# A change to a kernel

A Trainium2 kernel in raw Bass. Each change is traced through the code before it is run; then its result is given, and at the end why.

## The inputs

From the reference program:

~~~python
kernel_name = 'mk_lm_tower_d2_tok_ids256_r4_a52c7a'
~~~

The reference program's inputs, by name, type and shape:

~~~text
x: int32 [16, 256]
L0_tok_emb: float32 [64, 128]
L0_tok_pos: float32 [8, 128]
L0_tok_lw1: float32 [128, 256]
L0_tok_lb1: float32 [256]
L0_tok_lw2: float32 [256, 128]
L0_tok_lb2: float32 [128]
L0_tok_lln_g: float32 [128]
L0_tok_lln_b: float32 [128]
L0_tok_pool_w: float32 [128, 128]
L0_tok_pool_b: float32 [128]
L0_tok_msg_w1: float32 [256, 128]
L0_tok_msg_b1: float32 [128]
L0_tok_msg_w2: float32 [128, 128]
L0_tok_msg_b2: float32 [128]
L0_tok_upd_w1: float32 [256, 128]
L0_tok_upd_b1: float32 [128]
L0_tok_upd_w2: float32 [128, 128]
L0_tok_upd_b2: float32 [128]
L0_tok_mln_g: float32 [128]
L0_tok_mln_b: float32 [128]
L0_tok_bc_w: float32 [128, 128]
L0_tok_bc_b: float32 [128]
L0_tok_fln_g: float32 [128]
L0_tok_fln_b: float32 [128]
L0_tok_head_w: float32 [128, 64]
L0_attn_in_W: float32 [128, 64]
L0_attn_in_b: float32 [128]
L0_attn_A_W: float32 [2, 128, 128]
L0_attn_B_W: float32 [2, 128, 128]
L0_attn_B_b: float32 [2, 128]
L0_attn_C_W: float32 [2, 128, 128]
L0_attn_C_b: float32 [2, 128]
L0_attn_D_W: float32 [2, 128, 128]
L0_attn_D_b: float32 [2, 128]
L0_attn_ln_w: float32 [2, 128]
L0_attn_ln_b: float32 [2, 128]
L0_attn_out_W: float32 [64, 128]
L0_attn_out_b: float32 [64]
L0_ffn_gate_w: float32 [64, 8]
L0_ffn_gate_b: float32 [8]
L0_ffn_w1: float32 [8, 64, 256]
L0_ffn_b1: float32 [8, 256]
L0_ffn_w2: float32 [8, 256, 64]
L0_ffn_b2: float32 [8, 64]
L1_attn_Wq: float32 [64, 64]
L1_attn_Wk: float32 [64, 64]
L1_attn_Wv: float32 [64, 64]
L1_attn_Wo: float32 [64, 64]
L1_ffn_gamma: float32 [64]
L1_ffn_beta: float32 [64]
L1_ffn_Wr: float32 [64, 8]
L1_ffn_br: float32 [8]
L1_ffn_W1: float32 [8, 64, 128]
L1_ffn_b1: float32 [8, 128]
L1_ffn_W2: float32 [8, 128, 64]
L1_ffn_b2: float32 [8, 64]
~~~

## The kernel

This version passes the check below. Parts that the changes do not touch are left out, as marked.

~~~python
from contextlib import ExitStack
import numpy as np
# ... lines 3 to 8 stand in the diff
ACT = mybir.ActivationFunctionType
AX = mybir.AxisListType
P = 128
ROWS, STEPS = 16, 256
VOCAB, CHUNK, DIM = 64, 8, 128
HID, MODEL = 128, 64
NCHUNK = STEPS // CHUNK
NCV = NCHUNK * ROWS
WINDOW, ROUNDS = 4, 3
PAIRS = CHUNK // 2
TILES = ROWS * STEPS // P
HALVES = STEPS // P
# ... lines 21 to 26 stand in the diff
FRONT = {}
RNN = {}
VEC = {}
HALF = {}
ROW = {}
def _columns(table, parts):
    at = 0
    for name, width in parts:
        table[name] = (at, at + width)
        at += width
    return at
N_FRONT = _columns(FRONT, [("ident", P), ("lw1", 2 * DIM), ("lw2", 2 * DIM), ("pool", DIM), ("msg_self", DIM),
                           ("msg_nbr", DIM), ("msg_w2T", DIM), ("upd_self", DIM), ("upd_agg", DIM),
                           ("upd_w2", DIM), ("bc_w", DIM), ("head", MODEL)])
N_RNN = _columns(RNN, [("A0", HID), ("A1", HID), ("B0", HID), ("B1", HID), ("C0", HID), ("C1", HID),
# ... lines 42 to 60 stand in the diff
        vecs = sb("vecs", [P, N_VEC])
        half_w = sb("half_w", [MODEL, N_HALF])
# ... lines 63 to 69 stand in the diff
        def F(name):
            return front_w[:, FRONT[name][0]:FRONT[name][1]]
        def R(name):
            return rnn_w[:, RNN[name][0]:RNN[name][1]]
        def V(name, n=P):
            return vecs[0:n, VEC[name][0]:VEC[name][1]]
        def H64(name):
            return half_w[:, HALF[name][0]:HALF[name][1]]
        def B(name, n=P):
# ... lines 79 to 96 stand in the diff
        chunk_bc = sb("chunk_bc", [P, NCV])
        w_agg = sb("w_agg", [P, DIM])
# ... lines 99 to 105 left out
        combsq = sb("combsq", [P, NCHUNK, P])
        stats = sb("stats", [P, PAIRS, 6])
        mv = sb("mv", [P, PAIRS, 2])
        small = [sb(f"small{n}", [P, TILES]) for n in range(4)]
        small_i = sb("small_i", [P, TILES], I32)
        hres = sb("hres", [P, TILES, MODEL])
# ... lines 112 to 118 stand in the diff
        hs = sb("hs", [P, 2, 2, P])
        x2T = sb("x2T", [P, 4, P])
# ... lines 121 to 125 left out
        glog = sb("glog", [P, TILES, EXPERTS])
        ga = sb("ga", [P, TILES, EXPERTS])
        gb = sb("gb", [P, TILES, EXPERTS])
        hot = sb("hot", [P, TILES, EXPERTS])
        hot2 = sb("hot2", [P, TILES, EXPERTS])
# ... lines 131 to 145 stand in the diff
            if name not in events:
                events[name] = ctx.enter_context(nc.semaphore(name))
            return events[name]
        block = ctx.enter_context(nc.Block())
        @block.sync
        def _(sp):
            sp.dma_start(tok_i[0:VOCAB, :], tok[0:1, :].to_broadcast([VOCAB, PAIRS * NCV])).then_inc(ev("front_in"), 16)
# ... lines 153 to 165 stand in the diff
                               hres[:, n, :]).then_inc(ev("stored"), 16)
            pool.wait_ge(ev("stored"), 16 * TILES)
            for h in range(HALVES):
# ... lines 169 to 174 stand in the diff
                return nc.tensor.matmul(o, l, r, start=start, stop=stop)
            pe.wait_ge(ev("weights_in"), 16)
# ... lines 177 to 179 left out
            mm(bank[1][:, 0:DIM], F("msg_w2T"), F("upd_agg"))
            mm(bank[1][:, 128:129], F("upd_agg"), V("msg_b2"))
            mm(bank[1][:, 192:256], flnb_rep[:, :], F("head"))
            mm(bank[1][0:MODEL, 256:320], H64("Wq"), H64("Wk"))
            mm(bank[1][0:MODEL, 320:384], H64("Wv"), H64("WoT")).then_inc(ev("products"), 1)
# ... lines 185 to 189 left out
            for m in range(2):
                mm(bank[2 + m][:, :], F("lw1")[:, m * P:(m + 1) * P], feat[:, :]).then_inc(ev("fc1"), 1)
            pe.wait_ge(ev("gelu2"), 2)
# ... lines 193 to 196 left out
            t.then_inc(ev("fc2"), 1)
            pe.wait_ge(ev("onehot"), 1)
# ... lines 199 to 203 left out
            mm(bank[6][:, :], F("pool"), feat[:, :]).then_inc(ev("pooled"), 1)
            for r in range(ROUNDS):
                pe.wait_ge(ev("chunk_h"), r + 1)
                mm(bank[0][:, :], F("msg_self"), chunk_h[:, :])
                mm(bank[1][:, :], F("msg_nbr"), chunk_h[:, :]).then_inc(ev("msg_mm"), 1)
                mm(bank[2][:, :], F("upd_self"), chunk_h[:, :], True, False)
                pe.wait_ge(ev("agg"), r + 1)
                mm(bank[2][:, :], w_agg[:, :], agg[:, :], False, True).then_inc(ev("upd_mm"), 1)
# ... lines 212 to 224 left out
            mm(bank[1][:, :], bcb_c[:, :], ones[0:1, :], False, True).then_inc(ev("bc_mm"), 1)
            for c in range(CHUNK):
# ... lines 227 to 229 left out
                mm(bank[2 + c % 4][:, :], tablen[q, k, :], onehot[q, k, :]).then_inc(ev("comb_mm"), 1)
            pe.wait_ge(ev("combsq"), CHUNK)
# ... lines 232 to 237 left out
            def turn():
                for g in range(TILES // 4):
                    n = turned[0]
                    if n >= 4:
                        pe.wait_ge(ev("turn_copied"), n - 3)
                    for j in range(4):
                        t = nc.tensor.transpose(bank[n % 4][0:MODEL, j * P:(j + 1) * P],
                                                unorm[:, 4 * g + j, :], ident)
                    t.then_inc(ev("turned"), 1)
                    turned[0] += 1
            pe.wait_ge(ev("unorm"), 1)
            turn()
            for g in range(TILES // 4):
                pe.wait_ge(ev("turn_copied"), g + 1)
                if g >= 4:
                    pe.wait_ge(ev("x1T"), g - 3)
                mm(bank[4 + g % 4][:, :], H64("in_W"), uT[0:MODEL, g * 512:(g + 1) * 512]).then_inc(ev("x1_mm"), 1)
            pe.wait_ge(ev("x1T"), TILES // 4)
# ... lines 256 to 270 left out
            def block_out(l, k, x):
# ... lines 272 to 277 left out
                mm(bank[4 + l][:, 0:HID], x, skip_w[:, l, :], False, True).then_inc(ev(f"pre{l}_mm"), 1)
            inputs_into(0, 0, x1T[:, 0:P])
            for p in range(TILES + 4):
                first, second = p < TILES, 2 <= p < TILES + 2
                for c in range(CHUNK):
# ... lines 283 to 294 left out
                    if c == 2 and 4 <= p <= TILES + 3:
                        pe.wait_ge(ev("x3T"), p - 3)
                        mm(bank[7][:, P:P + MODEL], x3T[:, (p - 4) % 2, :], R("out")).then_inc(ev("out_mm"), 1)
                if 1 <= p <= TILES:
                    pe.wait_ge(ev("xhat0"), p)
                    nc.tensor.transpose(bank[6][:, 0:P], xhat[:, 0, :], ident).then_inc(ev("xhat0_T"), 1)
                if 3 <= p <= TILES + 2:
# ... lines 302 to 304 left out
                    nc.tensor.transpose(bank[7][:, 0:P], xhat[:, 1, :], ident).then_inc(ev("xhat1_T"), 1)
                if 1 <= p <= TILES:
                    pe.wait_ge(ev("x2T"), p)
# ... lines 308 to 341 stand in the diff
                m.then_inc(ev("gate_mm"), 1)
# ... lines 343 to 356 stand in the diff
                pe.wait_ge(ev("turn_copied"), 16 + g + 1)
                if g >= 2:
                    pe.wait_ge(ev("gT"), g - 1)
                mm(bank[4 + g % 2][0:MODEL, :], qk_w[:, :], uT[0:MODEL, g * 512:(g + 1) * 512]
                   ).then_inc(ev("g_mm"), 1)
            pe.wait_ge(ev("gT"), TILES // 4)
            def tokens(h, b):
                return slice((h * ROWS + b) * P, (h * ROWS + b + 1) * P)
# ... lines 365 to 372 left out
            def context(b):
# ... lines 374 to 377 left out
                mm(y[:, 0:MODEL], attnT[:, b % 2, 0, :], vmix[:, b % 2, 0, :])
                mm(y[:, MODEL:2 * MODEL], attnT[:, b % 2, 1, :], vmix[:, b % 2, 0, :], True, False)
                mm(y[:, MODEL:2 * MODEL], attnT[:, b % 2, 2, :], vmix[:, b % 2, 1, :], False, True
                   ).then_inc(ev("ctx_mm"), 1)
            scores(0)
            for b in range(ROWS):
                if b + 1 < ROWS:
# ... lines 385 to 395 stand in the diff
            act.dma_start(emb_sb[0:VOCAB, :], emb).then_inc(ev("emb_in"), 16)
            act.dma_start(emb_sb[VOCAB:P, :], emb).then_inc(ev("emb_in"), 16)
            for q in range(2):
                act.dma_start(pos_sb[VOCAB * q:VOCAB * (q + 1), :, :].rearrange("p k d -> p (k d)"),
                              pos[q:q + 1, :].to_broadcast([VOCAB, PAIRS * DIM])).then_inc(ev("emb_in"), 16)
            act.dma_start(half_w[:, :], half).then_inc(ev("half_in"), 16)
# ... lines 402 to 408 stand in the diff
            act.wait_ge(ev("front_in"), 64)
            for m in range(2):
                act.wait_ge(ev("fc1"), m + 1)
                fn(gelu2[:, m, :], bank[2 + m][:, :], ACT.Gelu, bias=V(f"lb1_{m}")).then_inc(ev("gelu2"), 1)
            for r in range(ROUNDS):
                for d in range(WINDOW + 1):
                    w = slice(d * ROWS, NCV)
# ... lines 416 to 420 left out
                    fn(o, act_in[:, d % 2, w], ACT.Gelu, bias=V("msg_b1")).then_inc(ev("msg_act"), 1)
                act.wait_ge(ev("upd_mm"), r + 1)
                fn(upd_in[:, :], bank[2][:, :], ACT.Gelu, bias=b_agg[:, :]).then_inc(ev("upd_act"), 1)
            for c in range(CHUNK):
                act.wait_ge(ev("comb"), c + 1)
                fn(combsq[:, :, c * ROWS:(c + 1) * ROWS], comb[:, :, c, :], ACT.Square).then_inc(ev("combsq"), 1)
            copied = [0]
            def copy_turned(**kw):
                for g in range(TILES // 4):
                    n = copied[0]
                    act.wait_ge(ev("turned"), n + 1)
                    fn(uT[0:MODEL, g * 512:(g + 1) * 512], bank[n % 4][0:MODEL, :], ACT.Identity, **kw
                       ).then_inc(ev("turn_copied"), 1)
                    copied[0] += 1
            copy_turned()
            for g in range(TILES // 4):
                act.wait_ge(ev("x1_mm"), g + 1)
                fn(x1T[:, g * 512:(g + 1) * 512], bank[4 + g % 4][:, :], ACT.Identity, bias=V("in_b")
                   ).then_inc(ev("x1T"), 1)
            for p in range(TILES + 2):
                for c in range(CHUNK):
                    for l, k in ((0, p), (1, p - 2)):
                        if not 0 <= k < TILES:
                            continue
                        col = slice(c * ROWS, (c + 1) * ROWS)
                        act.wait_ge(ev(f"preact{l}"), k * CHUNK + c + 1)
                        if k >= 2 and c == 0:
# ... lines 448 to 473 stand in the diff
            def rsqrt(y, x, t, yi):
                ts(yi, x.bitcast(I32), 1, None, ALU.logical_shift_right)
                dve.drain()
                ts(y.bitcast(I32), yi, -1.0, RSQRT_SEED, ALU.mult, ALU.add)
                for _ in range(3):
                    dve.drain()
                    tt(t, y, y, ALU.mult)
# ... lines 481 to 483 left out
                    last = stt(y, t, 1.5, y, ALU.add, ALU.mult)
                dve.drain()
                return last
            def per_tile(x, n=TILES, d=MODEL):
                return x.unsqueeze(2).to_broadcast([P, n, d])
            def per_feature(x, n, d):
                return x.unsqueeze(1).to_broadcast([P, n, d])
            def norm4(src, dst):
# ... lines 492 to 497 left out
                ts(small[1][:, 0:PAIRS], mv[:, :, 1], EPS, None, ALU.add)
                dve.drain()
                rsqrt(small[0][:, 0:PAIRS], small[1][:, 0:PAIRS], small[2][:, 0:PAIRS], small_i[:, 0:PAIRS])
                for k in range(PAIRS):
                    last = ts(dst[:, k, :], src[:, k, :], mv[:, k, 0:1], small[0][:, k:k + 1],
                              ALU.subtract, ALU.mult)
# ... lines 504 to 510 stand in the diff
            dve.drain()
            dve.wait_ge(ev("emb_in"), 64)
            tt(table[:, :, :], pos_sb[:, :, :], per_feature(emb_sb[:, :], PAIRS, DIM), ALU.add)
# ... lines 514 to 516 left out
            ts(flnb_rep[:, :], ones[:, 0:P], V("fln_b"), None, ALU.mult).then_inc(ev("flnb_rep"), 1)
            ts(onehot[:, :, :].rearrange("p k n -> p (k n)"), tok_i[:, :], V("vocab"), None, ALU.is_equal
               ).then_inc(ev("onehot"), 1)
            dve.wait_ge(ev("table_T"), 1)
            ts(feat[:, :], bank[0][:, :], V("lln_g"), V("lln_b"), ALU.mult, ALU.add).then_inc(ev("feat"), 1)
# ... lines 522 to 537 left out
            for l in range(2):
                tt(cd_b[:, l, :], B(f"C_b{l}"), B(f"D_b{l}"), ALU.add)
                last = tt(skip_w[:, l, :], R(f"D{l}"), ident, ALU.add)
            last.then_inc(ev("skip_w"), 1)
# ... lines 542 to 544 left out
            dve.wait_ge(ev("fc2"), 1)
# ... lines 546 to 555 left out
            ts(feat[:, :], bank[5][:, :], 1.0 / CHUNK, None, ALU.mult).then_inc(ev("chunk_mean"), 1)
            dve.wait_ge(ev("pooled"), 1)
            ts(chunk_h[:, :], bank[6][:, :], V("pool_b"), None, ALU.add).then_inc(ev("chunk_h"), 1)
            for r in range(ROUNDS):
# ... lines 560 to 580 left out
                tt(agg[:, :], agg[:, :], inv_cnt[:, :], ALU.mult).then_inc(ev("agg"), 1)
# ... lines 582 to 586 left out
                norm4(raw, act_in[:, 1, :].rearrange("p (k d) -> p k d", k=PAIRS)).then_inc(ev("h_norm"), 1)
# ... lines 588 to 608 left out
            def norm(h, twice=False):
# ... lines 610 to 624 left out
                if twice:
                    tt(small[3][:, :], small[3][:, :], small[0][:, :], ALU.mult)
                    dve.drain()
                    tt(small[3][:, :], small[3][:, :], small[0][:, :], ALU.mult)
                    dve.drain()
                    ts(small[1][:, :], small[3][:, :], EPS, None, ALU.add)
                    dve.drain()
                    nc.vector.tensor_copy(small[3][:, :], small[0][:, :])
                    dve.drain()
# ... lines 634 to 640 stand in the diff
                ls = slice(layers[0][0], layers[-1][0] + 1) if layers else None
                for l, k in layers:
                    dve.wait_ge(ev(f"pre{l}_mm"), k + 1)
                    tt(pre[:, l, :], bank[4 + l][:, 0:HID], cd_b[:, l, :], ALU.add).then_inc(ev(f"pre{l}_used"), 1)
                if layers:
# ... lines 646 to 655 left out
                    for l, k in layers:
                        ts(xhat[:, l, :], pre[:, l, :], rmv[:, l, 0:1], small[0][:, l:l + 1],
                           ALU.subtract, ALU.mult).then_inc(ev(f"xhat{l}"), 1)
                if 4 <= p:
# ... lines 660 to 662 left out
                    tt(hres[:, p - 4, :], hres[:, p - 4, :], usq[:, p - 4, :], ALU.add).then_inc(ev("h_out"), 1)
                for l, k in layers:
                    dve.wait_ge(ev(f"xhat{l}_T"), k + 1)
                    o = x2T[:, k % 4, :] if l == 0 else x3T[:, k % 2, :]
                    ts(o, bank[6 + l][:, 0:P], V(f"ln_w{l}"), V(f"ln_b{l}"), ALU.mult, ALU.add
                       ).then_inc(ev(f"x{l + 2}T"), 1)
                dve.drain()
            def first_of(src, dst):
                tt(dst, src, per_feature(B("down"), TILES, EXPERTS), ALU.mult)
                dve.drain()
                nc.vector.tensor_reduce(small[3][:, :], dst, AX.X, ALU.max)
                dve.drain()
                tt(dst, dst, per_tile(small[3][:, :], TILES, EXPERTS), ALU.is_equal)
            def gate_logits(bias, n):
                dve.wait_ge(ev("gate_mm"), n)
                tt(glog[:, :, :], bank[7][:, 0:TILES * EXPERTS].rearrange("p (t e) -> p t e", e=EXPERTS),
                   per_feature(bias, TILES, EXPERTS), ALU.add)
                dve.drain()
# ... lines 681 to 715 stand in the diff
            dve.drain()
            ts(hot2[:, :, :], ga[:, :, :], 0.0, None, ALU.is_equal)
            dve.drain()
            first_of(hot2[:, :, :], hot[:, :, :])
            dve.drain()
            tt(cum[0][:, :, :], hot[:, 0:ROWS, :], hot[:, ROWS:TILES, :], ALU.add)
# ... lines 722 to 731 left out
            tt(before[:, 0, :, :], cum[1 - a][:, :, :], hot[:, 0:ROWS, :], ALU.subtract)
            dve.drain().then_inc(ev("hot"), 1)
            dve.wait_ge(ev("gate_exp"), 1)
            nc.vector.tensor_reduce(small[1][:, :], gb[:, :, :], AX.X, ALU.add)
            dve.drain()
# ... lines 737 to 749 stand in the diff
                sc = bank[b % 2]
                if b >= 2:
                    dve.wait_ge(ev("ctx_mm"), b - 1)
                stt(attnT[:, b % 2, 0, :], sc[:, 0:P], 0.0, tri, ALU.max, ALU.mult)
                ts(attnT[:, b % 2, 1, :], sc[:, P:2 * P], 0.0, None, ALU.max)
                stt(attnT[:, b % 2, 2, :], sc[:, 2 * P:3 * P], 0.0, tri, ALU.max, ALU.mult)
                nc.vector.tensor_copy(vmix[:, b % 2, :, :].rearrange("p h d -> p (h d)"), bank[2 + b % 2][:, 0:2 * MODEL]
# ... lines 757 to 759 left out
                for h in range(HALVES):
                    last = stt(hrow[:, h * ROWS + b, :], bank[6 + b % 2][:, h * MODEL:(h + 1) * MODEL],
                               V(f"inv_count{h}"), hrow[:, h * ROWS + b, :], ALU.mult, ALU.add)
# ... lines 763 to 768 stand in the diff
            dve.drain()
            first_of(hot2[:, :, :], hot[:, :, :])
            dve.drain()
            stt(gb[:, :, :], hot[:, :, :], -FINITE / 2, ga[:, :, :], ALU.mult, ALU.add)
            dve.drain()
            nc.vector.tensor_reduce(small[0][:, :], gb[:, :, :], AX.X, ALU.max).then_inc(ev("gate_shift"), 1)
# ... lines 775 to 783 left out
            tt(small[2][:, :], small[1][:, :], small[3][:, :], ALU.mult)
            tt(ga[:, :, :], hot[:, :, :], per_tile(small[3][:, :], TILES, EXPERTS), ALU.mult)
            dve.drain()
            tt(gb[:, :, :], hot2[:, :, :], per_tile(small[2][:, :], TILES, EXPERTS), ALU.mult)
# ... lines 788 to 795 stand in the diff
    r = lambda n: a["L0_attn_" + n]
    e1 = lambda n: a["L0_ffn_" + n]
    at = lambda n: a["L1_attn_" + n]
    e2 = lambda n: a["L1_ffn_" + n]
    f32 = np.float32
    p = np.arange(P)
    tok = a["x"].reshape(ROWS, NCHUNK, PAIRS, 2).transpose(3, 2, 1, 0).reshape(2, PAIRS * NCV)
    pos = t("pos").reshape(PAIRS, 2, DIM).transpose(1, 0, 2).reshape(2, PAIRS * DIM)
    halves = lambda w: w.reshape(2, P, DIM).transpose(1, 0, 2).reshape(P, 2 * DIM)
    front = np.concatenate([np.eye(P, dtype=f32), t("lw1"), halves(t("lw2")), t("pool_w"), t("msg_w1")[:DIM],
                            t("msg_w1")[DIM:], t("msg_w2").T, t("upd_w1")[:DIM], t("upd_w1")[DIM:], t("upd_w2"),
                            t("bc_w"), t("head_w")], 1)
    tri = (p[:, None] <= p[None, :]).astype(f32)
    rnn = np.concatenate([r(n)[l].T for n in ("A_W", "B_W", "C_W", "D_W") for l in range(2)]
                         + [r("out_W").T, tri], 1)
# ... lines 811 to 825 stand in the diff
    return {k + "_dram": np.ascontiguousarray(v) for k, v in arrays.items()}
def kernel(**inputs):
# ... lines 828 to 831 left out
    args = {k[:-5]: nc.dram_tensor(k, v.shape, mybir.dt.from_np(v.dtype), kind="ExternalInput").ap()
            for k, v in arrays.items()}
    out = nc.dram_tensor("out_dram", (ROWS, STEPS, MODEL), F32, kind="ExternalOutput").ap()
    tower(nc, out=out, **args)
    got = run_bass_kernel_spmd(nc, [arrays], core_ids=[0])
    return got.results[0]["out_dram"]
~~~

## The check

Each version is built for the chip and then run in the instruction-level simulator with its race detector on. The run must end, and the outputs must be finite and agree with the reference within bounds. A version can fail by a data race, a semaphore race, a deadlock, NaN or inf, wrong values, a read of memory that it has not written, or a refusal by the build. The simulator fills memory that was never written with NaN and refuses most reads of bytes that still belong to an earlier tile.

## Change 1, to the kernel above

~~~diff
--- before.py
+++ after.py
@@ -3,6 +3,7 @@
 import concourse.bass as bass
 from concourse import mybir
 F32 = mybir.dt.float32
+BF16 = mybir.dt.bfloat16
 I32 = mybir.dt.int32
 U32 = mybir.dt.uint32
 ALU = mybir.AluOpType
@@ -21,6 +22,8 @@
 EXPERTS = 8
 F1, F2 = 256, 128
 CAPACITY = -(-5 * ROWS * STEPS // (4 * EXPERTS))
+SLOTS = EXPERTS * CAPACITY
+XT = CAPACITY // P
 EPS = 1e-5
 RSQRT_SEED = float(0x5F3759DF)
 FINITE = 3.4028234663852886e38
@@ -42,19 +45,22 @@
                        ("D0", HID), ("D1", HID), ("out", MODEL), ("tri", P)])
 N_VEC = _columns(VEC, [(n, 1) for n in ("vocab", "lln_g", "lln_b", "lb1_0", "lb1_1", "pool_b", "msg_b1", "msg_b2",
                                         "upd_b1", "mln_g", "mln_b", "fln_g", "fln_b", "in_b", "ln_w0", "ln_w1",
-                                        "ln_b0", "ln_b1", "inv_count0", "inv_count1")])
+                                        "ln_b0", "ln_b1", "inv_count0", "inv_count1", "gamma2", "beta2")
+                 + tuple(f"b1_top2_{e}" for e in range(EXPERTS))])
 N_HALF = _columns(HALF, [("in_W", HID), ("gate", EXPERTS), ("Wq", MODEL), ("Wk", MODEL), ("Wv", MODEL),
-                         ("WoT", MODEL), ("Wr", EXPERTS), ("gamma", 1), ("beta", 1)])
+                         ("WoT", MODEL), ("Wr", EXPERTS)])
 N_ROW = _columns(ROW, [("lb2", DIM), ("C_b0", HID), ("C_b1", HID), ("D_b0", HID), ("D_b1", HID), ("B_b0", HID),
                        ("B_b1", HID), ("bc_b", DIM), ("upd_b2", DIM), ("out_b", MODEL), ("gate_b", EXPERTS), ("br", EXPERTS),
-                       ("down", EXPERTS), ("b2_top1", EXPERTS * MODEL), ("b2_top2", EXPERTS * MODEL)])
-def tower(nc, tok, emb, pos, front, rnn, vec, half, row, w1a, w2a, w1b, w2b, out, dbg=None, stage=9):
+                       ("down", EXPERTS), ("base", EXPERTS), ("b2_top1", EXPERTS * MODEL), ("b2_top2", EXPERTS * MODEL)])
+def tower(nc, tok, emb, pos, front, rnn, vec, half, row, w1a, w2a, w1b, w2b, out):
     ctx = ExitStack()
     with ctx:
         def sb(name, shape, dt=F32):
             return ctx.enter_context(nc.sbuf_tensor(name, shape, dt))
         def sem(name):
             return ctx.enter_context(nc.semaphore(name))
+        slots_x = nc.dram_tensor("slots_x", (SLOTS, MODEL), F32, kind="Internal").ap()
+        slots_y = nc.dram_tensor("slots_y", (SLOTS, MODEL), F32, kind="Internal").ap()
         scratch = nc.dram_tensor("h_time_major", (STEPS, ROWS * MODEL), F32, kind="Internal").ap()
         front_w = sb("front_w", [P, N_FRONT])
         rnn_w = sb("rnn_w", [P, N_RNN])
@@ -63,7 +69,10 @@
         rows = sb("rows", [P, N_ROW])
         w1_top1 = sb("w1_top1", [MODEL + 1, EXPERTS, 2, P])
         w2_top1 = sb("w2_top1", [P, EXPERTS, 2, MODEL])
-        w1_top2 = sb("w1_top2", [MODEL + 1, EXPERTS, F2])
+        w1_top2 = sb("w1_top2", [P, EXPERTS * F2])
+        w1_hi = sb("w1_hi", [P, EXPERTS * F2], BF16)
+        w1_mid = sb("w1_mid", [P, EXPERTS * F2], BF16)
+        w1_lo = sb("w1_lo", [P, EXPERTS * F2], BF16)
         w2_top2 = sb("w2_top2", [P, EXPERTS, MODEL])
         ones = sb("ones", [P, NCV])
         mean_col = sb("mean_col", [P, 1])
@@ -79,18 +88,28 @@
             return rows[0:n, ROW[name][0]:ROW[name][1]]
         ident = F("ident")
         tri = R("tri")
-        tok_i = sb("tok_i", [P, PAIRS * NCV], I32)
-        onehot = sb("onehot", [P, PAIRS, NCV])
+        shared = sb("shared", [P, 7680])
+        def carve(at, dims, dt=F32):
+            n = int(np.prod(dims))
+            view = shared[:, at:at + n]
+            view = view if dt is F32 else view.bitcast(dt)
+            if len(dims) == 2:
+                view = view.rearrange("p (a b) -> p a b", a=dims[0])
+            if len(dims) == 3:
+                view = view.rearrange("p (a b c) -> p a b c", a=dims[0], b=dims[1])
+            return view, at + n
+        tok_i, at = carve(0, [PAIRS * NCV], I32)
+        onehot, at = carve(at, [PAIRS, NCV])
+        gelu2, at = carve(at, [2, NCV])
+        act_in, at = carve(at, [2, NCV])
+        act_out, at = carve(at, [2, NCV])
         emb_sb = sb("emb_sb", [P, DIM])
         pos_sb = sb("pos_sb", [P, PAIRS, DIM])
         table = sb("table", [P, PAIRS, DIM])
         tablen = sb("tablen", [P, PAIRS, DIM])
         feat = sb("feat", [P, NCV])
-        gelu2 = sb("gelu2", [P, 2, NCV])
         chunk_h = sb("chunk_h", [P, NCV])
         selfp = sb("selfp", [P, NCV])
-        act_in = sb("act_in", [P, 2, NCV])
-        act_out = sb("act_out", [P, 2, NCV])
         agg = sb("agg", [P, NCV])
         inv_cnt = sb("inv_cnt", [P, NCV])
         upd_in = sb("upd_in", [P, NCV])
@@ -112,7 +131,7 @@
         hrow = sb("hrow", [P, TILES, MODEL])
         unorm = sb("unorm", [P, TILES, MODEL])
         usq = sb("usq", [P, TILES, MODEL])
-        uT = sb("uT", [MODEL + 1, TILES * P])
+        uT = sb("uT", [MODEL, TILES * P])
         x1T = comb[:, :, :, :].rearrange("p n c b -> p (n c b)")
         cd_b = sb("cd_b", [P, 2, HID])
         skip_w = sb("skip_w", [P, 2, HID])
@@ -131,15 +150,32 @@
         coef = sb("coef", [P, TILES, EXPERTS])
         before = sb("before", [P, HALVES, ROWS, EXPERTS])
         cum = [sb(f"cum{n}", [P, ROWS, EXPERTS]) for n in range(2)]
-        hidden = sb("hidden", [P, 2, 2, 2 * P])
-        ycomb = sb("ycomb", [P, EXPERTS, MODEL])
+        place = sb("place", [P, TILES])
+        slot_in = sb("slot_in", [P, TILES], I32)
+        slot_of = sb("slot_of", [P, TILES], I32)
+        xs, at = carve(0, [EXPERTS * XT, MODEL])
+        xsT = sb("xsT", [MODEL + 1, 2, CAPACITY])
+        hid1, at = carve(at, [2, 2, CAPACITY])
+        ys, at = carve(at, [2, XT * MODEL])
+        ys = ys.rearrange("p q (t d) -> p q t d", d=MODEL)
+        guard, at = carve(at, [2, 8 * MODEL])
+        guard = [guard[:, 0, :], guard[:, 1, :]]
+        gmask, at = carve(at, [8 * MODEL], I32)
+        x1213 = x1T.bitcast(BF16)
+        x12 = x1213[:, 0:TILES * P]
+        x13 = x1213[:, TILES * P:2 * TILES * P]
+        x32, at = carve(0, [2, 512])
+        hidden, at = carve(at, [3, 512])
+        ycomb, at = carve(at, [4, EXPERTS, MODEL])
+        vmix, at = carve(at, [2, HALVES * MODEL])
+        vmix = vmix.rearrange("p q (h d) -> p q h d", h=HALVES)
+        attnT, at = carve(at, [2 * 3, P])
+        attnT = attnT.rearrange("p (q n) t -> p q n t", q=2)
         yred = sb("yred", [P, 4, MODEL])
-        ymask = sb("ymask", [P, MODEL], I32)
         qk_w = sb("qk_w", [MODEL, MODEL])
         vo_w = sb("vo_w", [MODEL, MODEL])
+        unorm2 = combsq
         gT = combsq[0:MODEL, :, :].rearrange("p n t -> p (n t)")
-        vmix = sb("vmix", [P, 2, HALVES, MODEL])
-        attnT = sb("attnT", [P, 2, 3, P])
         bank = [ctx.enter_context(nc.psum_tensor(f"bank{n}", [P, 512], F32)) for n in range(8)]
         events = {}
         def ev(name):
@@ -153,13 +189,38 @@
             sp.dma_start(tok_i[VOCAB:P, :], tok[1:2, :].to_broadcast([VOCAB, PAIRS * NCV])).then_inc(ev("front_in"), 16)
             sp.dma_start(vecs[:, :], vec).then_inc(ev("front_in"), 16)
             sp.dma_start(rows[:, :], row.to_broadcast([P, N_ROW])).then_inc(ev("front_in"), 16)
-            sp.wait_ge(ev("hrow_used"), 2)
+            sp.wait_ge(ev("scattered"), 16 * TILES)
+            for e in range(EXPERTS):
+                sp.dma_start(xs[:, e * XT:(e + 1) * XT, :], slots_x[e * CAPACITY:(e + 1) * CAPACITY, :]
+                             .rearrange("(t p) d -> p t d", p=P)).then_inc(ev(f"xs{e}"), 16)
+            for e in range(EXPERTS):
+                sp.wait_ge(ev("ys"), e + 1)
+                sp.dma_start(slots_y[e * CAPACITY:(e + 1) * CAPACITY, :].rearrange("(t p) d -> p t d", p=P),
+                             ys[:, e % 2, :, :]).then_inc(ev(f"ys_stored{e % 2}"), 16)
+            sp.wait_ge(ev("hrow_used"), 1)
             for h in range(HALVES):
                 sp.dma_start(out.rearrange("b (h p) d -> h p b d", h=HALVES)[h],
                              hrow[:, h * ROWS:(h + 1) * ROWS, :]).then_inc(ev("written"), 16)
             sp.wait_ge(ev("written"), 16 * HALVES)
         @block.gpsimd
         def _(pool):
+            pool.memset(unorm[:, :, :], 0.0)
+            pool.drain()
+            zero = unorm[:, :, :].rearrange("p t d -> p (t d)")[:, 0:SLOTS * MODEL // (2 * P)]
+            for h in range(2):
+                pool.dma_start(slots_x.rearrange("(h p n) d -> h p (n d)", h=2, p=P)[h], zero
+                               ).then_inc(ev("slots_zeroed"), 16)
+            pool.wait_ge(ev("experts_in"), 80)
+            pool.tensor_copy(w1_hi[:, :], w1_top2[:, :])
+            pool.drain()
+            pool.tensor_tensor(w1_top2[:, :], w1_top2[:, :], w1_hi[:, :], ALU.subtract)
+            pool.drain()
+            pool.tensor_copy(w1_mid[:, :], w1_top2[:, :])
+            pool.drain()
+            pool.tensor_copy(w1_lo[MODEL:P, :], w1_hi[MODEL:P, :])
+            pool.drain()
+            pool.tensor_tensor(w1_lo[0:MODEL, :], w1_top2[0:MODEL, :], w1_mid[0:MODEL, :], ALU.subtract)
+            pool.drain().then_inc(ev("w1_parts"), 1)
             for n in range(TILES):
                 pool.wait_ge(ev("h_out"), n + 1)
                 pool.dma_start(scratch[n * CHUNK:(n + 1) * CHUNK, :].rearrange("c (b d) -> (c b) d", b=ROWS),
@@ -169,6 +230,19 @@
                 pool.dma_start(hrow[:, h * ROWS:(h + 1) * ROWS, :],
                                scratch[h * P:(h + 1) * P, :].rearrange("p (b d) -> p b d", b=ROWS)
                                ).then_inc(ev("by_rows"), 16)
+            pool.wait_ge(ev("slots_zeroed"), 32)
+            pool.wait_ge(ev("slot"), 1)
+            for n in range(TILES):
+                pool.indirect_dma_start(slots_x, bass.IndirectOffsetOnAxis(ap=slot_in[:, n:n + 1], axis=0),
+                                        unorm[:, n, :], None, bounds_check=SLOTS - 1, oob_is_err=False
+                                        ).then_inc(ev("scattered"), 16)
+            for q in range(2):
+                pool.wait_ge(ev(f"ys_stored{q}"), 16 * EXPERTS // 2)
+            for n in range(TILES):
+                pool.indirect_dma_start(usq[:, n, :], None, slots_y,
+                                        bass.IndirectOffsetOnAxis(ap=slot_of[:, n:n + 1], axis=0),
+                                        bounds_check=SLOTS - 1, oob_is_err=False
+                                        ).then_inc(ev(f"gathered{n // 8}"), 16)
         @block.tensor
         def _(pe):
             def mm(o, l, r, start=True, stop=True):
@@ -308,34 +382,6 @@
                     if p >= 3:
                         pe.wait_ge(ev("state1"), (p - 2) * CHUNK)
                     inputs_into(1, p - 1, x2T[:, (p - 1) % 4, :])
-            def experts(tag, hidden_blocks, per_unit, w1, w2):
-                units = EXPERTS // per_unit
-                def first(it, u):
-                    pe.wait_ge(ev(f"hidden_{tag}"), it * 2 * units + (u + 1))
-                    for j in range(2):
-                        m = mm(bank[u % 2][:, j * 256:(j + 1) * 256], w1(u % units, j),
-                               uT[:, bass.ds(it * 512 + 256 * (u // units), 256)])
-                    m.then_inc(ev(f"fc1_{tag}"), 1)
-                def second(it, u):
-                    pe.wait_ge(ev(f"hidden_{tag}"), it * 2 * units + (u + 3))
-                    for t in range(2):
-                        tile = 2 * (u // units) + t
-                        if u % units == 0:
-                            pe.wait_ge(ev(f"y_used_{tag}"), it * 4 + (tile + 1))
-                        for j in range(2):
-                            e = u % units * per_unit + (j if per_unit == 2 else 0)
-                            m = mm(bank[4 + tile][:, e * MODEL:(e + 1) * MODEL],
-                                   hidden[:, u % 2, j, t * P:(t + 1) * P], w2(e, j),
-                                   per_unit == 2 or j == 0, per_unit == 2 or j == 1)
-                        if u % units == units - 1:
-                            m.then_inc(ev(f"y_{tag}"), 1)
-                    pe.drain().then_inc(ev(f"hid_used_{tag}"), 1)
-                with pe.Fori(0, TILES // 4) as it:
-                    first(it, 0)
-                    for u in range(2 * units):
-                        if u + 1 < 2 * units:
-                            first(it, u + 1)
-                        second(it, u)
             def gates(w, n):
                 for t in range(TILES):
                     m = mm(bank[7][:, t * EXPERTS:(t + 1) * EXPERTS], uT[0:MODEL, t * P:(t + 1) * P], w)
@@ -343,14 +389,44 @@
             pe.wait_ge(ev("unorm"), 2)
             turn()
             pe.wait_ge(ev("turn_copied"), 16)
-            pe.wait_ge(ev("experts_in"), 64)
+            pe.wait_ge(ev("experts_in"), 80)
             gates(H64("gate"), 0)
             pe.wait_ge(ev("hot"), 1)
             mm(bank[6][:, 0:TILES * EXPERTS], tri, hot[:, :, :].rearrange("p t e -> p (t e)"), True, False)
             mm(bank[6][:, 0:TILES * EXPERTS], ones[:, 0:P], before[:, :, :, :].rearrange("p h b e -> p (h b e)"),
                False, True).then_inc(ev("place_mm"), 1)
-            pe.wait_ge(ev("coef"), 1)
-            experts("a", 2, 1, lambda u, j: w1_top1[:, u, j, :], lambda e, j: w2_top1[:, e, j, :])
+            def places_T(e):
+                pe.wait_ge(ev(f"xs{e}"), 16)
+                if e:
+                    pe.wait_ge(ev("xsT"), 2 * e)
+                for t in range(XT):
+                    m = nc.tensor.transpose(bank[t // 4][0:MODEL, (t % 4) * P:(t % 4 + 1) * P],
+                                            xs[:, e * XT + t, :], ident)
+                m.then_inc(ev("xs_T"), 1)
+            def places_fc1(e):
+                pe.wait_ge(ev("xsT"), 2 * e + 2)
+                if e:
+                    pe.wait_ge(ev("hid1"), 3 * e)
+                for m in range(2):
+                    mm(bank[2 + m][:, :], w1_top1[:, e, m, :], xsT[:, e % 2, 0:512]).then_inc(ev("fc1_a"), 1)
+                for m in range(2):
+                    t = mm(bank[4][:, m * P:(m + 1) * P], w1_top1[:, e, m, :], xsT[:, e % 2, 512:CAPACITY])
+                t.then_inc(ev("fc1_a"), 1)
+            def places_fc2(e):
+                pe.wait_ge(ev("hid1"), 3 * e + 3)
+                if e >= 2:
+                    pe.wait_ge(ev("ys"), e - 1)
+                for t in range(XT):
+                    for j in range(2):
+                        m = mm(bank[5 + e % 2][:, t * MODEL:(t + 1) * MODEL],
+                               hid1[:, e % 2, j, t * P:(t + 1) * P], w2_top1[:, e, j, :], j == 0, j == 1)
+                m.then_inc(ev("fc2_a"), 1)
+            places_T(0)
+            for e in range(EXPERTS):
+                places_fc1(e)
+                if e + 1 < EXPERTS:
+                    places_T(e + 1)
+                places_fc2(e)
             pe.wait_ge(ev("unorm"), 3)
             turn()
             for g in range(TILES // 4):
@@ -385,11 +461,44 @@
                     scores(b + 1)
                 context(b)
             pe.wait_ge(ev("unorm"), 4)
-            turn()
-            pe.wait_ge(ev("turn_copied"), 32)
+            for g in range(TILES // 4):
+                if g >= 2:
+                    pe.wait_ge(ev("x32"), g - 1)
+                for j in range(4):
+                    t = nc.tensor.transpose(bank[g % 2][:, j * P:(j + 1) * P],
+                                            unorm2[:, 4 * g + j, :], ident)
+                t.then_inc(ev("turned2"), 1)
+            pe.wait_ge(ev("x32"), TILES // 4)
             gates(H64("Wr"), 1)
-            pe.wait_ge(ev("coef"), 2)
-            experts("b", 1, 2, lambda u, j: w1_top2[:, 2 * u + j, :], lambda e, j: w2_top2[:, e, :])
+            pe.wait_ge(ev("w1_parts"), 1)
+            def unit(c, e):
+                return c * EXPERTS + e
+            def fc1(c, e):
+                n = unit(c, e)
+                pe.wait_ge(ev("x13"), c + 1)
+                if n >= 3:
+                    pe.wait_ge(ev("hidden"), n - 2)
+                z, w, x = bank[n % 3][:, :], slice(e * F2, (e + 1) * F2), slice(c * 512, (c + 1) * 512)
+                mm(z, w1_hi[:, w], x12[:, x], True, False)
+                mm(z, w1_mid[:, w], x12[:, x], False, False)
+                mm(z, w1_lo[:, w], x13[:, x], False, True).then_inc(ev("fc1_b"), 1)
+            def fc2(c, e):
+                n = unit(c, e)
+                pe.wait_ge(ev("hidden"), n + 1)
+                for t in range(4):
+                    if e == 0 and c:
+                        pe.wait_ge(ev("y_used"), 4 * (c - 1) + t + 1)
+                    m = mm(bank[4 + t][:, e * MODEL:(e + 1) * MODEL], hidden[:, n % 3, t * P:(t + 1) * P],
+                           w2_top2[:, e, :])
+                m.then_inc(ev("fc2_b"), 1)
+            units = [(c, e) for c in range(TILES // 4) for e in range(EXPERTS)]
+            pe.wait_ge(ev("coef"), 1)
+            fc1(*units[0])
+            fc1(*units[1])
+            for n, u in enumerate(units):
+                if n + 2 < len(units):
+                    fc1(*units[n + 2])
+                fc2(*u)
         @block.scalar
         def _(act):
             act.dma_start(front_w[:, :], front).then_inc(ev("weights_in"), 16)
@@ -402,7 +511,8 @@
             act.dma_start(rnn_w[:, :], rnn).then_inc(ev("rnn_in"), 16)
             act.dma_start(w1_top1[:, :, :, :].rearrange("p e j f -> p (e j f)"), w1a).then_inc(ev("experts_in"), 16)
             act.dma_start(w2_top1[:, :, :, :].rearrange("p e j f -> p (e j f)"), w2a).then_inc(ev("experts_in"), 16)
-            act.dma_start(w1_top2[:, :, :].rearrange("p e f -> p (e f)"), w1b).then_inc(ev("experts_in"), 16)
+            for h in range(2):
+                act.dma_start(w1_top2[h * MODEL:(h + 1) * MODEL, :], w1b).then_inc(ev("experts_in"), 16)
             act.dma_start(w2_top2[:, :, :].rearrange("p e f -> p (e f)"), w2b).then_inc(ev("experts_in"), 16)
             def fn(o, i, f, **kw):
                 return nc.scalar.activation(o, i, f, **kw)
@@ -448,26 +558,45 @@
                             act.wait_ge(ev(f"pre{l}_mm"), k - 1)
                         fn(hs[:, l, k % 2, col], bank[2 * l + k % 2][:, col], ACT.Tanh
                            ).then_inc(ev(f"state{l}"), 1)
-            def experts(tag, f, units):
-                act.sem_inc(ev(f"hidden_{tag}"), 2)
-                with act.Fori(0, TILES // 4) as it:
-                    for u in range(2 * units):
-                        act.wait_ge(ev(f"fc1_{tag}"), it * 2 * units + (u + 1))
-                        act.wait_ge(ev(f"hid_used_{tag}"), it * 2 * units + (u + 1))
-                        fn(hidden[:, u % 2, :, :].rearrange("p j t -> p (j t)"), bank[u % 2][:, :], f
-                           ).then_inc(ev(f"hidden_{tag}"), 1)
             copy_turned()
             act.wait_ge(ev("gate_shift"), 1)
             fn(gb[:, :, :], ga[:, :, :], ACT.Exp).then_inc(ev("gate_exp"), 1)
-            experts("a", ACT.Relu, EXPERTS)
+            for e in range(EXPERTS):
+                act.wait_ge(ev("xs_T"), e + 1)
+                if e >= 2:
+                    act.wait_ge(ev("fc1_a"), 3 * (e - 1))
+                fn(xsT[0:MODEL, e % 2, 0:512], bank[0][0:MODEL, :], ACT.Copy).then_inc(ev("xsT"), 1)
+                fn(xsT[0:MODEL, e % 2, 512:CAPACITY], bank[1][0:MODEL, 0:P], ACT.Copy).then_inc(ev("xsT"), 1)
+                if e >= 2:
+                    act.wait_ge(ev("fc2_a"), e - 1)
+                for m in range(2):
+                    act.wait_ge(ev("fc1_a"), 3 * e + m + 1)
+                    fn(hid1[:, e % 2, m, 0:512], bank[2 + m][:, :], ACT.Relu).then_inc(ev("hid1"), 1)
+                act.wait_ge(ev("fc1_a"), 3 * e + 3)
+                fn(hid1[:, e % 2, :, 512:CAPACITY], bank[4][:, 0:2 * P].rearrange("p (m t) -> p m t", m=2), ACT.Relu
+                   ).then_inc(ev("hid1"), 1)
             copy_turned()
             for g in range(TILES // 4):
                 act.wait_ge(ev("g_mm"), g + 1)
                 fn(gT[:, g * 512:(g + 1) * 512], bank[4 + g % 2][0:MODEL, :], ACT.Copy).then_inc(ev("gT"), 1)
-            copy_turned(scale=H64("gamma"), bias=H64("beta"))
+            for g in range(TILES // 4):
+                x = slice(g * 512, (g + 1) * 512)
+                act.wait_ge(ev("turned2"), g + 1)
+                if g >= 2:
+                    act.wait_ge(ev("x13"), g - 1)
+                fn(x32[:, g % 2, :], bank[g % 2][:, :], ACT.Identity, scale=V("gamma2"), bias=V("beta2"))
+                act.drain()
+                fn(uT[0:MODEL, x], x32[0:MODEL, g % 2, :], ACT.Copy)
+                fn(x12[:, x], x32[:, g % 2, :], ACT.Copy)
+                act.drain().then_inc(ev("x32"), 1)
             act.wait_ge(ev("gate_shift"), 2)
             fn(small[1][:, :], small[0][:, :], ACT.Exp).then_inc(ev("gate_exp"), 1)
-            experts("b", ACT.Gelu, EXPERTS // 2)
+            for n in range(EXPERTS * TILES // 4):
+                act.wait_ge(ev("fc1_b"), n + 1)
+                if n >= 3:
+                    act.wait_ge(ev("fc2_b"), n - 2)
+                fn(hidden[:, n % 3, :], bank[n % 3][:, :], ACT.Gelu, bias=V(f"b1_top2_{n % EXPERTS}")
+                   ).then_inc(ev("hidden"), 1)
         @block.vector
         def _(dve):
             tt, ts, stt = nc.vector.tensor_tensor, nc.vector.tensor_scalar, nc.vector.scalar_tensor_tensor
@@ -504,7 +633,7 @@
                 return last
             nc.vector.memset(ones[:, :], 1.0)
             nc.vector.memset(mean_col[:, :], 1.0 / DIM)
-            nc.vector.memset(uT[MODEL:MODEL + 1, :], 1.0)
+            nc.vector.memset(xsT[MODEL:MODEL + 1, :, :], 1.0)
             nc.vector.memset(inv_cnt[:, WINDOW * ROWS:], 1.0 / (WINDOW + 1))
             for n in range(WINDOW):
                 nc.vector.memset(inv_cnt[:, n * ROWS:(n + 1) * ROWS], 1.0 / (n + 1))
@@ -634,7 +763,11 @@
                     rsqrt(small[0][:, :], small[1][:, :], small[2][:, :], small_i[:, :])
                     tt(small[0][:, :], small[0][:, :], small[3][:, :], ALU.mult)
                     dve.drain()
-                tt(unorm[:, :, :], unorm[:, :, :], per_tile(small[0][:, :]), ALU.mult).then_inc(ev("unorm"), 1)
+                for q in range(2 if twice else 1):
+                    o = unorm2[:, :, q * MODEL:(q + 1) * MODEL] if twice else unorm[:, :, :]
+                    last = tt(o, unorm[:, :, :], per_tile(small[0][:, :]), ALU.mult)
+                last.then_inc(ev("unorm"), 1)
+            dve.wait_ge(ev("slots_zeroed"), 32)
             norm(hres)
             for p in range(1, TILES + 4):
                 layers = [(l, k) for l, k in ((0, p - 1), (1, p - 3)) if 0 <= k < TILES]
@@ -681,35 +814,6 @@
                 nc.vector.tensor_reduce(small[0][:, :], glog[:, :, :], AX.X, ALU.max)
                 dve.drain()
                 return tt(ga[:, :, :], glog[:, :, :], per_tile(small[0][:, :], TILES, EXPERTS), ALU.subtract)
-            def experts(tag, b2, guard):
-                dve.sem_inc(ev(f"y_used_{tag}"), 4)
-                dve.sem_inc(ev(f"hid_used_{tag}"), 2)
-                y2 = ycomb[:, :, :].rearrange("p e d -> p (e d)")
-                with dve.Fori(0, TILES // 4) as it:
-                    for tl in range(4):
-                        dve.wait_ge(ev(f"y_{tag}"), it * 4 + (tl + 1))
-                        tt(y2, bank[4 + tl][:, :], b2, ALU.add).then_inc(ev(f"y_used_{tag}"), 1)
-                        dve.drain()
-                        c = coef[:, bass.ds(it * 4 + tl, 1), :].rearrange("p t e -> p (t e)")
-                        tt(ycomb[:, :, :], ycomb[:, :, :], c.unsqueeze(2).to_broadcast([P, EXPERTS, MODEL]), ALU.mult)
-                        dve.drain()
-                        y, lo, hi, absy = (yred[:, n, :] for n in range(4))
-                        nc.vector.tensor_reduce(y, ycomb[:, :, :].rearrange("p e d -> p d e"), AX.X, ALU.add)
-                        dve.drain()
-                        if guard:
-                            ts(lo, y, -FINITE, -1e4, ALU.is_lt, ALU.mult)
-                            ts(hi, y, FINITE, 1e4, ALU.is_gt, ALU.mult)
-                            ts(absy, y, -FINITE, None, ALU.is_ge)
-                            dve.drain()
-                            tt(lo, lo, hi, ALU.add)
-                            stt(ymask[:, :], y, FINITE, absy, ALU.is_le, ALU.mult)
-                            dve.drain()
-                            nc.vector.copy_predicated(lo, ymask[:, :], y)
-                            dve.drain()
-                            y = lo
-                        h = hrow[:, bass.ds(it * 4 + tl, 1), :].rearrange("p t d -> p (t d)")
-                        tt(h, h, y, ALU.add)
-                        dve.drain()
             dve.wait_ge(ev("by_rows"), 32)
             norm(hrow)
             gate_logits(B("gate_b"), 1).then_inc(ev("gate_shift"), 1)
@@ -737,13 +841,48 @@
             nc.vector.reciprocal(small[2][:, :], small[1][:, :])
             dve.drain()
             dve.wait_ge(ev("place_mm"), 1)
-            stt(ga[:, :, :], bank[6][:, 0:TILES * EXPERTS].rearrange("p (t e) -> p t e", e=EXPERTS), float(CAPACITY),
-                hot[:, :, :], ALU.is_le, ALU.mult)
-            dve.drain()
-            tt(coef[:, :, :], ga[:, :, :], per_tile(small[2][:, :], TILES, EXPERTS), ALU.mult
-               ).then_inc(ev("coef"), 1)
-            dve.drain()
-            experts("a", B("b2_top1"), True)
+            counts = bank[6][:, 0:TILES * EXPERTS].rearrange("p (t e) -> p t e", e=EXPERTS)
+            tt(ga[:, :, :], counts, hot[:, :, :], ALU.mult)
+            tt(gb[:, :, :], hot[:, :, :], per_feature(B("base"), TILES, EXPERTS), ALU.mult)
+            dve.drain()
+            nc.vector.tensor_reduce(place[:, :], ga[:, :, :], AX.X, ALU.add)
+            nc.vector.tensor_reduce(small[0][:, :], gb[:, :, :], AX.X, ALU.add)
+            dve.drain()
+            stt(slot_of[:, :], place[:, :], float(CAPACITY), small[0][:, :], ALU.min, ALU.add)
+            ts(small[1][:, :], place[:, :], float(CAPACITY), float(SLOTS), ALU.is_gt, ALU.mult)
+            tt(small[3][:, :], place[:, :], small[0][:, :], ALU.add)
+            ts(place[:, :], place[:, :], float(CAPACITY), None, ALU.is_le)
+            dve.drain()
+            tt(slot_in[:, :], small[1][:, :], small[3][:, :], ALU.add)
+            tt(place[:, :], place[:, :], small[2][:, :], ALU.mult)
+            dve.drain().then_inc(ev("slot"), 1)
+            for e in range(EXPERTS):
+                dve.wait_ge(ev("fc2_a"), e + 1)
+                if e >= 2:
+                    dve.wait_ge(ev(f"ys_stored{e % 2}"), 16 * (e // 2))
+                b2 = rows[:, ROW["b2_top1"][0] + e * MODEL:ROW["b2_top1"][0] + (e + 1) * MODEL]
+                tt(ys[:, e % 2, :, :], bank[5 + e % 2][:, 0:XT * MODEL].rearrange("p (t d) -> p t d", d=MODEL),
+                   per_feature(b2, XT, MODEL), ALU.add).then_inc(ev("ys"), 1)
+            for g in range(4):
+                dve.wait_ge(ev(f"gathered{g}"), 16 * 8)
+                q = slice(8 * g, 8 * g + 8)
+                y = usq[:, q, :].rearrange("p t d -> p (t d)")
+                lo, hi = guard[0], guard[1]
+                tt(usq[:, q, :], usq[:, q, :], per_tile(place[:, q], 8), ALU.mult)
+                dve.drain()
+                ts(lo, y, -FINITE, -1e4, ALU.is_lt, ALU.mult)
+                ts(hi, y, FINITE, 1e4, ALU.is_gt, ALU.mult)
+                dve.drain()
+                tt(lo, lo, hi, ALU.add)
+                dve.drain()
+                ts(hi, y, -FINITE, None, ALU.is_ge)
+                dve.drain()
+                stt(gmask[:, :], y, FINITE, hi, ALU.is_le, ALU.mult)
+                dve.drain()
+                nc.vector.copy_predicated(lo, gmask[:, :], y)
+                dve.drain()
+                tt(hrow[:, q, :], hrow[:, q, :], guard[0].rearrange("p (t d) -> p t d", d=MODEL), ALU.add)
+            dve.drain()
             norm(hrow)
             for b in range(ROWS):
                 dve.wait_ge(ev("score_mm"), b + 1)
@@ -763,6 +902,17 @@
                 last.then_inc(ev("ctx"), 1)
             dve.drain()
             norm(hrow, twice=True)
+            for g in range(TILES // 4):
+                x = slice(g * 512, (g + 1) * 512)
+                low = slice(MODEL, P)
+                dve.wait_ge(ev("x32"), g + 1)
+                nc.vector.tensor_copy(x13[0:MODEL, x], x12[0:MODEL, x])
+                tt(x32[low, g % 2, :], x32[low, g % 2, :], x12[low, x], ALU.subtract)
+                dve.drain()
+                nc.vector.tensor_copy(x12[low, x], x32[low, g % 2, :])
+                dve.drain()
+                tt(x13[low, x], x32[low, g % 2, :], x12[low, x], ALU.subtract)
+                dve.drain().then_inc(ev("x13"), 1)
             gate_logits(B("br"), 2)
             dve.drain()
             ts(hot2[:, :, :], ga[:, :, :], 0.0, None, ALU.is_equal)
@@ -788,8 +938,21 @@
             dve.drain()
             tt(coef[:, :, :], ga[:, :, :], gb[:, :, :], ALU.add).then_inc(ev("coef"), 1)
             dve.drain()
-            experts("b", B("b2_top2"), False)
-            dve.drain().then_inc(ev("hrow_used"), 2)
+            for c in range(TILES // 4):
+                dve.wait_ge(ev("fc2_b"), EXPERTS * (c + 1))
+                for t in range(4):
+                    tt(ycomb[:, t, :, :].rearrange("p e d -> p (e d)"), bank[4 + t][:, :], B("b2_top2"), ALU.add
+                       ).then_inc(ev("y_used"), 1)
+                dve.drain()
+                for t in range(4):
+                    tt(ycomb[:, t, :, :], ycomb[:, t, :, :],
+                       coef[:, 4 * c + t, :].unsqueeze(2).to_broadcast([P, EXPERTS, MODEL]), ALU.mult)
+                dve.drain()
+                for t in range(4):
+                    nc.vector.tensor_reduce(yred[:, t, :], ycomb[:, t, :, :].rearrange("p e d -> p d e"), AX.X, ALU.add)
+                dve.drain()
+                tt(hrow[:, 4 * c:4 * c + 4, :], hrow[:, 4 * c:4 * c + 4, :], yred[:, :, :], ALU.add)
+            dve.drain().then_inc(ev("hrow_used"), 1)
 def _program_inputs(x):
     a = {k: np.ascontiguousarray(v) for k, v in x.items()}
     t = lambda n: a["L0_tok_" + n]
@@ -811,15 +974,16 @@
     inv = (1.0 / np.maximum(np.arange(STEPS), 1)).astype(f32).reshape(HALVES, P)
     cols = [(p % VOCAB).astype(f32), t("lln_g"), t("lln_b"), t("lb1")[:P], t("lb1")[P:], t("pool_b"), t("msg_b1"),
             t("msg_b2"), t("upd_b1"), t("mln_g"), t("mln_b"), t("fln_g"), t("fln_b"), r("in_b"), r("ln_w")[0],
-            r("ln_w")[1], r("ln_b")[0], r("ln_b")[1], inv[0], inv[1]]
-    half = np.concatenate([r("in_W").T, e1("gate_w"), at("Wq"), at("Wk"), at("Wv"), at("Wo").T, e2("Wr"),
-                           e2("gamma")[:, None], e2("beta")[:, None]], 1)
+            r("ln_w")[1], r("ln_b")[0], r("ln_b")[1], inv[0], inv[1],
+            np.tile(e2("gamma"), 2), np.tile(e2("beta"), 2)] + [e2("b1")[e] for e in range(EXPERTS)]
+    half = np.concatenate([r("in_W").T, e1("gate_w"), at("Wq"), at("Wk"), at("Wv"), at("Wo").T, e2("Wr")], 1)
     row = np.concatenate([t("lb2"), r("C_b").reshape(-1), r("D_b").reshape(-1), r("B_b").reshape(-1), t("bc_b"),
                           t("upd_b2"), r("out_b"), e1("gate_b"), e2("br"), np.arange(EXPERTS, 0, -1).astype(f32),
+                          (np.arange(EXPERTS) * CAPACITY - 1).astype(f32),
                           e1("b2").reshape(-1), e2("b2").reshape(-1)])[None]
     w1a = np.concatenate([e1("w1"), e1("b1")[:, None, :]], 1).transpose(1, 0, 2).reshape(MODEL + 1, -1)
     w2a = e1("w2").reshape(EXPERTS, 2, P, MODEL).transpose(2, 0, 1, 3).reshape(P, -1)
-    w1b = np.concatenate([e2("W1"), e2("b1")[:, None, :]], 1).transpose(1, 0, 2).reshape(MODEL + 1, -1)
+    w1b = e2("W1").transpose(1, 0, 2).reshape(MODEL, -1)
     w2b = e2("W2").transpose(1, 0, 2).reshape(P, -1)
     arrays = {"tok": tok, "emb": t("emb"), "pos": pos, "front": front, "rnn": rnn, "vec": np.stack(cols, 1),
               "half": half, "row": row, "w1a": w1a, "w2a": w2a, "w1b": w1b, "w2b": w2b}
~~~

### Trace

1. The hunks, in order.
   - BF16, SLOTS = 8·640 = 5120 and XT = 5 are added. `vec` gains gamma2, beta2 and 8 bias columns, `half` loses two columns, `row` gains `base`.
   - DRAM `slots_x` and `slots_y` are new. `w1_top2` becomes [P, 1024], with bf16 parts hi/mid/lo.
   - `shared` [P, 7680] is carved for token buffers and later ones. `uT` shrinks to 64 rows. New names are `place`, `slot_in`, `slot_of`, `xsT`, `x12`/`x13` over `comb`, and `unorm2` over `combsq`.
   - SP loads `xs` and stores `ys`. Pool zeroes slots, splits w1, scatters and gathers.
   - PE and ACT lose the Fori experts and gain places_* (banks 0-6) and fc1/fc2 (banks 0-2, 4-7). DVE gains slot arithmetic, the grouped guard, the x13 split and a new final loop. Host arrays follow.

2. Extents of `shared`, in fp32 columns (NCV = 512). Early: tok_i 0-2048, onehot -4096, gelu2 -5120, act_in -6144, act_out -7168. Middle: xs 0-2560, hid1 -5120, ys -5760, guard -6784, gmask -7296. Late: x32 0-1024, hidden -2560, ycomb -4608, vmix -4864, attnT -5632. All end below 7680.

3. Can a middle buffer overwrite a live early one? The xs loads wait for `scattered` 512. Scatters wait for `slot`, which DVE raises after the RNN and the gates, hence after every token-stage read. ACT writes hid1 after `xs_T`, later still. Late against middle: vmix and attnT cover hid1 and ys. DVE has by then waited for `fc2_a` 8 and all four `gathered` counts of 128; the gathers wait for both `ys_stored` at 64. Thus hid1 reads and ys stores are over.

4. Space. The tensors, those on the left-out lines included, come to roughly 206 KiB per partition against 224 − 16, about 208 KiB. Growth in bytes: shared 30720 + parts 6144 + xsT 5120 + place and slots 384 = 42368. Removed: 28672 token buffers + hidden 4096 + ycomb 2048 + ymask 256 + vmix 1024 + attnT 3072 = 39168. The net is +3200, and columns add 32 + 40 − 8 = 64, so +3264. Lines 99-105 and 121-125 are left out, so the exact total cannot be formed from the print; the estimate leaves about 2 KB. This remains a small risk.

5. Initial zeroing. Pool memsets `unorm`, drains, and sends 1280 columns to each half: 2·128·20 rows of 64 = 5120 rows. DVE waits for `slots_zeroed` 32 before `norm(hres)` overwrites the source, and Pool waits for the same count before scattering.

6. Weight split. `experts_in` now receives five increments of 16, which matches 80 in both waits. Rows 64-127 repeat W1. Pool forms hi, the residual, mid, then lo (hi copied below, the third part above), draining between each. Operands are all SBUF, legal for Pool. PE waits for `w1_parts`.

7. Slots. place is the 1-based count in the expert and base is 640e − 1, so the first token of expert 0 goes to 0 and the 640th of expert 7 to 5119. Overflow adds 5120, above bounds_check 5119, so it is dropped. `slot_of` uses min(place, 640), always valid. Is `place` overwritten by `is_le` while read? The readers come earlier on DVE, and the Trainium skill's VectorE page puts a pipeline flush between operations; whether the detector takes either as order is open. This is write-after-read with no wait or drain between; the next reader follows a drain.

8. Scatters. 32 DMAs write `slots_x` without waits between them. The skill's DMA page requires unique indices; counts make every kept index unique across all tiles. Every `slots_y` row is stored before the gathers (8 × 640), so no read hits unwritten DRAM.

9. First experts, e=0: T(0) fills bank 0 and 128 columns of bank 1; ACT raises xsT to 2. fc1 writes banks 2, 3, 4 with fc1_a = 3; ACT raises hid1 to 3; fc2 writes bank 5. e=1: T waits xsT 2, fc1 waits hid1 3, fc2 uses bank 6. Was bank 6 still read as `counts`? That read precedes `slot`, so it is ordered. e=2: ACT waits fc1_a 3 and fc2_a 1; PE waits ys 1; DVE waits ys_stored0 16. e=7: ACT waits fc1_a 18 and fc2_a 6; DVE waits ys_stored1 48. PE issues fc1(e), T(e+1), fc2(e), and ACT copies e+1 only after hid1 of e, so no cycle forms. Row 64 of xsT is set by the early memset and never overwritten.

10. Accumulation in fc2: each t issues j=0 with start, then j=1 at once. A later start clears bits of the bank but not data of finished groups, as the PSUM page says. Bank 4's two column groups are single matmuls.

11. Guard. lo, hi and gmask are each drained before the dependent read. The weight `place` is (count ≤ 640)/sum, the same factor as the old coef, and b2 is added before it, as before.

12. Final transposes. g uses bank g%2, and g ≥ 2 waits for x32 g−1. ACT's reuse of x32[g%2] waits for x13 g−1. At g=7: 6 and 6. `unorm2` shares bytes with gT, whose last score reads precede the last ctx. After the split, x12 holds x1 above and x2 below; x13 holds x1 and x3. The three matmuls yield w1(x1+x2) + w2(x1+x2) + w3x1 + w1x3; the omitted terms are at fp32 rounding size. DVE operands both start at partition 64.

13. Final units, 64 in all. n=3: fc1 waits hidden 1; ACT n=3 waits fc2_b 1. n=63: 61 and 61. PE issues fc1(n+2) before fc2(n), needing hidden n; ACT unit n−1 needs fc2_b n−3, already issued. Column c: DVE waits fc2_b 8(c+1); PE at c+1, tile t waits y_used 4c+t+1, the release of that bank. `coef` is now raised once and waited at 1. Bank 7 holds gate logits read before coef.

14. Counts elsewhere: unorm rises to 4, turn_copied to 24, gate_mm as before, hrow_used 1 against 1. The vec list has 20 + 2 + 8 entries on both sides.

15. Forecast: no fault is established. The riskiest new access is the reuse of `shared` by xs and hid1 behind indirect DMAs, closed by `sp.wait_ge(ev("scattered"), 16 * TILES)`. What remains open is space, the overwrite of `place` and how the detector treats unordered scatters to one DRAM tensor. A pass is expected.

Verdict before the run: it passes the check (chance of passing: 80 in 100).

### Result

The version passed the check.

## Why change 1 passed

A near version failed with a semaphore race:

~~~text
SemaphoreRace: DVE (I-7160) waits for semaphore $111 ys_stored >= 16, which can be met by SP (I-66) (incremented it to 16) and also by SP (I-68) (incremented it to 32): on hardware the wait may pass after either.
~~~

From that version to this one:

~~~diff
--- before.py
+++ after.py
@@ -53,5 +53,5 @@
                        ("B_b1", HID), ("bc_b", DIM), ("upd_b2", DIM), ("out_b", MODEL), ("gate_b", EXPERTS), ("br", EXPERTS),
                        ("down", EXPERTS), ("base", EXPERTS), ("b2_top1", EXPERTS * MODEL), ("b2_top2", EXPERTS * MODEL)])
-def tower(nc, tok, emb, pos, front, rnn, vec, half, row, w1a, w2a, w1b, w2b, out, dbg=None, stage=9):
+def tower(nc, tok, emb, pos, front, rnn, vec, half, row, w1a, w2a, w1b, w2b, out):
     ctx = ExitStack()
     with ctx:
@@ -197,5 +197,5 @@
                 sp.wait_ge(ev("ys"), e + 1)
                 sp.dma_start(slots_y[e * CAPACITY:(e + 1) * CAPACITY, :].rearrange("(t p) d -> p t d", p=P),
-                             ys[:, e % 2, :, :]).then_inc(ev("ys_stored"), 16)
+                             ys[:, e % 2, :, :]).then_inc(ev(f"ys_stored{e % 2}"), 16)
             sp.wait_ge(ev("hrow_used"), 1)
             for h in range(HALVES):
@@ -237,5 +237,6 @@
                                         unorm[:, n, :], None, bounds_check=SLOTS - 1, oob_is_err=False
                                         ).then_inc(ev("scattered"), 16)
-            pool.wait_ge(ev("ys_stored"), 16 * EXPERTS)
+            for q in range(2):
+                pool.wait_ge(ev(f"ys_stored{q}"), 16 * EXPERTS // 2)
             for n in range(TILES):
                 pool.indirect_dma_start(usq[:, n, :], None, slots_y,
@@ -859,5 +860,5 @@
                 dve.wait_ge(ev("fc2_a"), e + 1)
                 if e >= 2:
-                    dve.wait_ge(ev("ys_stored"), 16 * (e - 1))
+                    dve.wait_ge(ev(f"ys_stored{e % 2}"), 16 * (e // 2))
                 b2 = rows[:, ROW["b2_top1"][0] + e * MODEL:ROW["b2_top1"][0] + (e + 1) * MODEL]
                 tt(ys[:, e % 2, :, :], bank[5 + e % 2][:, 0:XT * MODEL].rearrange("p (t d) -> p t d", d=MODEL),
~~~

The easiest place to break is the double-buffered store of `ys`. SP issues store e once `ys` reaches e+1 and never waits for store e−1, so stores 0 and 1 can be in flight together.

In the near version both raised one `ys_stored`. DVE at e=2 needs store 0 finished before it overwrites `ys[:, 0]`, and waited for 16. The message says that I-66 or I-68 can supply that 16; these are stores 0 and 1, since only the stores raise it and each adds 16. The store of `ys[:, 1]` could release the wait while `ys[:, 0]` was still being read.

This version uses `.then_inc(ev(f"ys_stored{e % 2}"), 16)` and `dve.wait_ge(ev(f"ys_stored{e % 2}"), 16 * (e // 2))`. Store 2 also raises `ys_stored0`, but SP needs `ys` 3 for it, which DVE raises only after seeing `ys_stored0` 16. Each semaphore therefore has one store in flight, and 16, 32 and 48 each have a single source. Pool's wait for 64 on each covers all eight stores.

The rule is in the message and in the Trainium skill's DMA page: two DMAs in flight must not share a semaphore on which a partial total is awaited, when the increment that the wait does not count is ordered neither after the wait nor after the increments that it counts. No run of the near version on a chip is shown.

The trace in hindsight. The forecast was right. Step 9 came nearest: it recounts DVE's waits, 16 on `ys_stored0` at e=2 and 48 on `ys_stored1` at e=7. It does not ask which stores could meet them, nor derive that store e+2 depends on the wait for store e, so the main risk was closed only by count. Step 15 named the reuse of `shared` as riskiest instead. Step 4's printed total is a rough estimate and rests partly on left-out lines; the pass settles that the build finds space. It also settles that the detector accepts the 32 scatters into `slots_x`, awaited only at their full total of 512.

To carry over. When a change adds double-buffered DMA stores, check each partial-count wait for whether a second store in flight can raise the same semaphore by an increment ordered neither after the wait nor after the increments that it counts. With one semaphore per buffer, check also that the next store's increment is ordered after the wait for the earlier store or after the earlier store's increment.
